# A change to a kernel

A Trainium2 kernel in raw Bass. Each change is traced through the code before it is run; then its result is given, and at the end why.

## The inputs

From the reference program:

~~~python
kernel_name = 'mk_xattn_ffn_d1_seqx_r4_475a6a'
~~~

The reference program's inputs, by name, type and shape:

~~~text
x: float32 [2, 512, 512]
ctx_2048: float32 [2, 1024, 512]
L0_xattn_q_w: float32 [512, 512]
L0_xattn_q_b: float32 [512]
L0_xattn_k_w: float32 [512, 512]
L0_xattn_k_b: float32 [512]
L0_xattn_v_w: float32 [512, 512]
L0_xattn_v_b: float32 [512]
L0_xattn_k_img_w: float32 [512, 512]
L0_xattn_k_img_b: float32 [512]
L0_xattn_v_img_w: float32 [512, 512]
L0_xattn_v_img_b: float32 [512]
L0_xattn_o_w: float32 [512, 512]
L0_xattn_o_b: float32 [512]
L0_xattn_norm_q_w: float32 [512]
L0_xattn_norm_k_w: float32 [512]
L0_xattn_norm_k_img_w: float32 [512]
L0_ffn_in_gamma: float32 [512]
L0_ffn_in_beta: float32 [512]
L0_ffn_agg_w: float32 [512, 512]
L0_ffn_agg_b: float32 [512]
L0_ffn_pn_gamma: float32 [512]
L0_ffn_pn_beta: float32 [512]
L0_ffn_d1_w: float32 [512, 2048]
L0_ffn_d1_b: float32 [2048]
L0_ffn_d2_w: float32 [2048, 512]
L0_ffn_d2_b: float32 [512]
L0_ffn_bc_w: float32 [512, 512]
L0_ffn_bc_b: float32 [512]
L0_ffn_gate_w: float32 [512, 512]
L0_ffn_gate_b: float32 [512]
L0_ffn_out_gamma: float32 [512]
L0_ffn_out_beta: float32 [512]
~~~

## The kernel

This version passes the check below. Parts that the changes do not touch are left out, as marked.

~~~python
from contextlib import ExitStack
import numpy as np
import concourse.bass as bass
from concourse import mybir
F32 = mybir.dt.float32
F32R = mybir.dt.float32r
ALU = mybir.AluOpType
ACT = mybir.ActivationFunctionType
AX = mybir.AxisListType
P = 128
D = 512
KC = D // P
NB = 2
TOK = 512
KEYS = 1024
IMG = 257
IMG_CHUNK = IMG // P
NH = 16
HD = D // NH
HPG = P // HD
NG = NH // HPG
QH = TOK // 2
NU = 2 * NB * NG
CH = KEYS // P
PAIRS = 6
NP = 4
ORDER = (3, 4, 5, 6, 7, 2, 0, 1)
N_ADDED = 5
HALF_1_DONE = 1 + max(ORDER.index(c) for c in range(4, 8))
NX = 4
XS = 6
# ... lines 32 to 39 stand in the diff
K_STEPS = 4
O_AT = ((38, 40), (67, 66), (101, 102))
EPS_LN = 1e-5
EPS = 1e-6
SCALE = 1.0 / float(np.sqrt(np.float32(HD)))
COLS = ['L0_xattn_q_b', 'L0_xattn_k_b', 'L0_xattn_k_img_b', 'L0_xattn_norm_q_w', 'L0_xattn_norm_k_w',
        'L0_xattn_norm_k_img_w', 'L0_xattn_v_b', 'L0_xattn_v_img_b', 'L0_ffn_in_gamma', 'L0_ffn_in_beta',
        'L0_ffn_pn_gamma', 'L0_ffn_pn_beta']
# ... lines 48 to 56 stand in the diff
def make_plan():
    plan = []
    add = lambda *e: plan.append(e)
    def proj(tile, ocs=range(KC)):
        kind = TILES[tile]
        for oc in ocs:
            for piece in range(2 if kind[0] == 'k' and kind[2] == 0 else 1):
                add('proj', tile, oc, piece)
    def v(b, chunks):
        for c in chunks:
            if c == IMG_CHUNK:
                add('vimg', b)
                add('vstore', b, c)
            add('v', b, c)
            add('vstore', b, c if c < IMG_CHUNK else c + 1)
    split = lambda name: add('split', SPLIT_OF[name])
    for kc in range(KC):
        add('split', 2 * kc)
        add('split', 2 * kc + 1)
        add('k01', kc)
    add('consts')
    split('c00')
    split('wki')
    proj(0)
    proj(1, (0,))
    split('wvi')
    proj(1, (1,))
    split('wv')
    add('sumsq', 0)
    proj(1, (2, 3))
    add('xstat', 1)
    add('xnorm', 1)
    for c in range(4):
        v(0, (c,))
        add('norm', 0, c)
        if c == 1:
            split('wq')
        if c == 1:
            add('sumsq', 1)
    v(0, (4,))
    add('xstat', 0)
# ... lines 98 to 146 left out
    before = {0: (('norm', 4, 1), ('load_v', 0), ('load_v', 1)), 1: (('sumsq', 5), ('norm', 4, 2)), 2: (('norm', 4, 3), ('norm', 5, 0)),
              3: (('norm', 5, 1), ('norm', 5, 2)), 4: (('norm', 5, 3), ('load_k', 2, 1), ('load', 2))}
    for c in range(CH):
# ... lines 150 to 155 left out
        if c == 5:
            add('shift', 0)
        if c == 6:
            add('spread', 0)
    ahead = 8 + LEAD
    extra, post = {}, {}
    def at(step, *e):
        extra.setdefault(step, []).append(e)
        if e[0] == 'ch_stat':
            post.setdefault(step, []).append(('ch_rstd', e[1]))
    def behind(step, *e):
        post.setdefault(step, []).append(e)
    def summed(step, *e):
        behind(step, *e)
        behind(step, 'ch_stat', e[1] + 3 if e[0] == 'ch_sum' else 2)
        at(step + 1, 'ch_rstd', e[1] + 3 if e[0] == 'ch_sum' else 2)
    at(67, 'ch_row')
    at(69, 'ch_stat', 0)
    at(70, 'ch_ln', 0)
    at(70, 'ch_stat', 1)
    at(71, 'ch_ln', 1)
    at(72, 'ch_turn', 0)
    for k in range(K_STEPS):
        s = 8 * (9 + k)
        if k == 0:
            summed(s + 1, 'ch_agg', 0)
        behind(s + 2, 'ch_ln', 2 + k)
        at(s + 3, 'ch_copy', 2 + k)
        at(s + 4, 'ch_turn', 1 + k)
        for kc in range(KC):
            at(s + 5, 'ch_d1', k, kc)
        at(s + 6, 'ch_gelu', k)
        at(s + 7, 'ch_hT', k)
        for m in range(KC):
            at(s + 8, 'ch_d2', k, m)
        if k < K_STEPS - 1:
            summed(s + 9, 'ch_sum', k)
        else:
            behind(s + 9, 'ch_sum', k)
            behind(s + 9, 'ch_copy', 3 + k)
    s = 8 * (9 + K_STEPS) + 2
    behind(s, 'ch_turn', 1 + K_STEPS)
    behind(s + 1, 'ch_bc')
    s += 4
    at(s, 'ch_spread', 0)
    at(s + 1, 'ch_spread', 1)
# ... lines 202 to 216 stand in the diff
                behind(O_AT[k][n], 'o', k, n)
            else:
                extra.setdefault(O_AT[k][n], []).insert(0, ('o', k, n))
    assert max(extra) < 8 * NU
    values = 0
    def loads(r):
        if r % 8 == 5 and r // 8 + 3 < NU:
            add('load_k', r // 8 + 3, 1)
        if r % 8 == 0 and r > 0 and r // 8 + 2 < NU:
            add('load', r // 8 + 2)
        if r % 8 == 1 and r // 8 + 1 < NU and r > 8:
            add('load_v', r // 8 + 1)
    def value_products(end):
        nonlocal values
        while values < end:
            add('PV', values)
            values += 1
            if values % 8 == 0:
                u = values // 8 - 1
                if u not in FOLDED or values // 8 in PAIRED:
                    add('sums', u)
                add('attn', u)
                if u not in FOLDED and values // 8 not in PAIRED:
                    add('attn_log', u)
                    add('attn_exp', u)
    def fillers(r):
        if r == 2:
            add('late', r)
        elif r == 10:
            add('phase2')
        elif r % 8 == 7 and 2 <= r // 8 < XS + 2:
            add('bias', r // 8 - 2)
        elif r in LATE_AT:
            add('late', 3 + LATE_AT.index(r))
        for e in extra.get(r, []):
            plan.append(e)
    def maxima(t):
        if t % 8 == 0 and t // 8 <= NU:
            add('maxes', t // 8 - 1)
        if t < 8 * NU:
            add('S1', t)
    r = 0
    while r < 8 * NU + 2:
        t = r + ahead
        if r // 8 in PAIRED:
            add('S2', r)
            if r % 8 == 2 and r > 8:
                add('attn_log', r // 8 - 1)
            loads(r)
            maxima(t)
            maxima(t + 1)
            add('S2', r + 1)
            if r % 8 == 2 and r > 8:
                add('attn_exp', r // 8 - 1)
            loads(r + 1)
            if t % 8 == 0 and t <= 8 * NU:
                add('shift', t // 8 - 1)
                add('spread', t // 8 - 1)
            value_products(r)
            fillers(r)
            fillers(r + 1)
            if r % 8 == 4 and r > 8:
                add('weigh', r // 8 - 1)
            plan += post.get(r, []) + post.get(r + 1, [])
            r += 2
            continue
        if r < 8 * NU:
            add('S2', r)
            if t % 8 == 1 and t <= 8 * NU + 1:
                add('shift', t // 8 - 1)
            loads(r)
        value_products(min(r, 8 * NU))
        if r % 8 == 1 and r // 8 - 1 in FOLDED:
            add('sums', r // 8 - 1)
            add('attn_log', r // 8 - 1)
        if r % 8 == 2 and r // 8 - 1 in FOLDED:
            add('attn_exp', r // 8 - 1)
        if t % 8 == 0 and t // 8 <= NU:
            add('maxes', t // 8 - 1)
        fillers(r)
        if r % 8 == (3 if r // 8 - 1 in FOLDED else 1) and 8 < r < 8 * NU:
            add('weigh', r // 8 - 1)
        if t < 8 * NU:
            add('S1', t)
        if t % 8 == 1 and t <= 8 * NU + 1:
# ... lines 302 to 308 stand in the diff
TILE_TOKENS = (0, 1, 1, 0, 1, 0)
PIECES = [(n, kc) for kc in range(KC) for n in ('c01', 'wk')]
SPLITS = [n for n, kc in PIECES] + ['c00', 'wki', 'wvi', 'wv', 'wq', 'c10', 'c11a', 'c11b']
SPLIT_OF = {n: i for i, n in enumerate(SPLITS)}
JOBS = {'xT': 'dve', 'proj': 'act', 'sumsq': 'act', 'v': 'act', 'vimg': 'act', 'shift': 'shift', 'o': 'dve',
        'ch_turn': 'dve', 'ch_agg': 'act', 'ch_d1': 'dve', 'ch_hT': 'act', 'ch_d2': 'act', 'ch_sum': 'act',
        'ch_bc': 'dve', 'ch_spread': 'dve', 'f_turn': 'dve', 'f_gate': 'dve'}
PV_BANK = 3
SUM_BANK = 6
SHARED_BANK = 7
def build(nc, T, out):
    plan = make_plan()
    jobs = [e for e in plan if e[0] in JOBS and not (e[0] in ('ch_d1', 'ch_d2') and e[2] < KC - 1)
            and not (e[0] == 'f_gate' and e[2] == 0)]
    for n, e in enumerate(plan):
        if e[0] in ('ch_d1', 'ch_d2', 'f_gate') and e[2] == 0:
            end = plan.index((e[0], e[1], 1 if e[0] == 'f_gate' else KC - 1))
            within = [x for x in plan[n:end] if x[0] in JOBS and x[:2] != e[:2]]
            assert not within, within
    job_at = {e: n for n, e in enumerate(jobs)}
    in_plan = {e: n for n, e in enumerate(plan)}
    last_v = job_at[('v', 1, CH - 1)]
    n_s1 = sum(in_plan[e] < in_plan[('S1', 0)] for e in jobs)
    bank_of = [n % 8 if n < n_s1 else SHARED_BANK if n > last_v or e[0] == 'shift' else 3 + (n - n_s1) % 4 for n, e in enumerate(jobs)]
    for n, e in enumerate(jobs):
        if e[0] == 'ch_d1' or e[0] == 'ch_turn' and 1 <= e[1] <= K_STEPS:
            bank_of[n] = SUM_BANK
    tile_bank = {n: n % 3 for n in range(2 * (8 + LEAD))}
    tile_after = {n: ('tile', n - 3) for n in range(3, 2 * (8 + LEAD))}
    job_after = {}
    free = [SHARED_BANK, 0, 1, 2]
    user = {SHARED_BANK: ('job', job_at[('shift', 0)])}
    user.update({n % 3: ('tile', n) for n in range(2 * (8 + LEAD) - 3, 2 * (8 + LEAD))})
    step = 0
    def take(banks, who):
        bank = next(b for b in free if b in banks)
        free.remove(bank)
        free.append(bank)
        was, user[bank] = user[bank], who
        return bank, was
    for e in plan:
        if e[0] == 'S2':
            step = e[1]
        paired = step // 8 in PAIRED
        if e[0] == 'S1' and e[1] >= 8 + LEAD:
            for n in (2 * e[1], 2 * e[1] + 1):
                tile_bank[n], tile_after[n] = take((0, 1, 2, SHARED_BANK) if paired else (0, 1, 2), ('tile', n))
        elif e in job_at and job_at[e] > last_v and bank_of[job_at[e]] != SUM_BANK and e != ('shift', 0):
            n = job_at[e]
            late = in_plan[e] > in_plan[('S1', 8 * NU - 1)] and (n - 1 in job_after or e[0].startswith('f_'))
            bank_of[n], job_after[n] = take((0, 1, 2, SHARED_BANK) if paired or late else (SHARED_BANK,), ('job', n))
    def adds_before(u):
        return sum(N_ADDED - 1 + (v in FOLDED) for v in range(u))
    def emptied(n):
        eng = JOBS[jobs[n][0]]
        return eng, sum(JOBS[e[0]] == eng for e in jobs[:n + 1])
# ... lines 365 to 382 left out
    with ctx:
        base = (nc.sbuf_base + 63) // 64 * 64
        KB_ = 1024
# ... lines 386 to 443 left out
        wbuf = sb("wbuf", [P, KC, D], F32, rest)
        o = rest + 8 * KB_
        chx = sb("chx", [32, D], F32, o)
        th = sb("th", [32, D], F32, o + 2 * KB_)
        hb = sb("hb", [P, D], F32, o + 4 * KB_)
        hT = sb("hT", [P, KC, P], F32, o + 6 * KB_)
        tT = sb("tT", [P, KC, 32], F32, o + 8 * KB_)
        x2e = sb("x2e", [P, 8 - XS, D], F32, arena)
        x2n = sb("x2n", [P, NX, D], F32, arena + 4 * KB_)
        wg = sb("wg", [P, KC, D], F32, arena + 65 * KB_)
        gbias = sb("gbias", [P, D], F32R, arena + 12 * KB_)
        onesr = sb("onesr", [P, P], F32R, arena + 14 * KB_)
        xTt = sb("xTt", [P, 2, 2, KC, P], F32R, arena + 24 * KB_)
        g_parts = sb("g_parts", [P, 2, KC, D], F32R, arena + 73 * KB_)
        zt = sb("zt", [P, NX, D], F32, arena + 16 * KB_)
        attT = sb("attT", [P, NG, QH], F32, rest + 16 * KB_ + 512)
        bcb1 = sb("bcb1", [P, D], F32, rest + 20 * KB_ + 512)
        x2s = sb("x2s", [P, XS, D], F32, rest + 22 * KB_ + 512)
        def residual(f):
            return x2s[:, f, :] if f < XS else x2e[:, f - XS, :]
        psum = ctx.enter_context(nc.psum_tensor("psum", [P, 8, 512], F32))
        score2 = psum[:, 4:6, :].rearrange("p b n -> p (b n)")
        kscr = nc.dram_tensor("kscr", (2, NB, D, KEYS), F32).ap()
        iscr = nc.dram_tensor("iscr", (4 * HPG, HPG, KEYS), F32).ap()
        qscr = nc.dram_tensor("qscr", (2, 2, D, NB * QH), F32).ap()
        vscr = nc.dram_tensor("vscr", (NB, CH + 1, P, D), F32).ap()
        def sem(name):
            return ctx.enter_context(nc.semaphore(name))
        const_loaded = sem("const_loaded")
        rows_loaded = sem("rows_loaded")
        ind_copied = sem("ind_copied")
        ind_placed = [sem(f"ind_placed{i}") for i in range(3)]
        x_loaded = [sem(f"x_loaded{i}") for i in range(2)]
        piece_loaded = [sem(f"piece_loaded{i}") for i in range(len(PIECES))]
        in_loaded = {n: sem("loaded_" + n) for n in SPLITS[len(PIECES):]}
        hi_done = sem("hi_done")
        lo_done = sem("lo_done")
        x_mean = sem("x_mean")
        x_rstd = sem("x_rstd")
        xn_done = sem("xn_done")
        xhi_done = sem("xhi_done")
        job_done = sem("job_done")
        shift_written = sem("shift_written")
        sums_done = sem("sums_done")
        emptied_by = {'act': sem("emptied_by_act"), 'dve': sem("emptied_by_dve"), 'shift': shift_written}
        sumsq_added = sem("sumsq_added")
        rms_done = sem("rms_done")
        norm_done = sem("norm_done")
        hl_stored = [sem(f"hl_stored{i}") for i in range(2)]
        v_stored = [sem(f"v_stored{i}") for i in range(4)]
        q_loaded = [sem(f"q_loaded{i}") for i in range(3)]
        k_loaded = [[sem(f"k{half}_loaded{i}") for i in range(3)] for half in range(2)]
        v_loaded = [sem(f"v_loaded{i}") for i in range(2)]
        s1_done = sem("s1_done")
        max_done = sem("max_done")
        negm_done = sem("negm_done")
        negm_order = sem("negm_order")
        s2_done = sem("s2_done")
        exp2_done = sem("exp2_done")
        pv_done = sem("pv_done")
        pv_emptied = sem("pv_emptied")
        sum_logged = sem("sum_logged")
        rsum_done = sem("rsum_done")
        added_done = sem("added_done")
        attn_mult = sem("attn_mult")
        attn_done = sem("attn_done")
        act_order = sem("act_order")
        dve_order = sem("dve_order")
        pool_order = sem("pool_order")
        qw_ready = sem("qw_ready")
        ones_ready = sem("ones_ready")
        res_loaded, res2_loaded = sem("res_loaded"), sem("res2_loaded")
        res_ready = sem("res_ready")
        late_loaded = {n: sem("loaded_" + n) for n in ('wg', 'd1', 'd2')}
        wo_loaded, w_loaded = sem("wo_loaded"), sem("w_loaded")
        chx_zero = sem("chx_zero")
        row_loaded = sem("row_loaded")
        ch_stats = sem("ch_stats")
        ch_rstd = sem("ch_rstd")
        ch_summed = sem("ch_summed")
        ch_norm = sem("ch_norm")
        gelu_in = sem("gelu_in")
        gelu_done = sem("gelu_done")
        tb_ready = sem("tb_ready")
        f_stats = sem("f_stats")
        f_rstd = sem("f_rstd")
        x2_stats = sem("x2_stats")
        x2_rstd = sem("x2_rstd")
        x2_terms = sem("x2_terms")
        g_hi, g_lo, gbias_ready = sem("g_hi"), sem("g_lo"), sem("gbias_ready")
        xt_hi = sem("xt_hi")
        x2n_done, x2n_last = sem("x2n_done"), sem("x2n_last")
        z_exp = sem("z_exp")
        gate_done = sem("gate_done")
        mix_done = sem("mix_done")
        x2b_ready = sem("x2b_ready")
        out_ready = sem("out_ready")
        out_stored = sem("out_stored")
        pieces_before = [sum(len(pieces(t)) for t in range(n)) * KC for n in range(7)]
        def stores_of(tiles):
            return 16 * (4 * tiles // 2)
        def v_stores(slot, chunks):
            return 16 * ((chunks - slot + 3) // 4)
        n_const, n_rows = 2, 1 + 3 + 4 + 2
        tok_of = {('k', 0, 0): 'c00', ('k', 0, 1): 'c01', ('k', 1, 0): 'c10', ('k', 1, 1): 'c11b'}
        def last_job(test):
            return max(n for n, e in enumerate(jobs) if test(e))
        last_q = [last_job(lambda e: e[0] == 'proj' and e[1] == 3 - h) for h in range(2)]
        def split_parts(i):
            name = SPLITS[i]
            if i < len(PIECES):
                kc = PIECES[i][1]
                if name == 'wk':
                    return w_in['wk'][:, kc, :], w_parts['wk'][:, 0, kc, :], w_parts['wk'][:, 1, kc, :], piece_loaded[i]
                return c_in['c01'][:, kc, :], token_parts[0][:, 0, kc, :], token_parts[0][:, 1, kc, :], piece_loaded[i]
            if name[0] == 'w':
                return w_in[name][:], w_parts[name][:, 0], w_parts[name][:, 1], in_loaded[name]
            if name[:3] == 'c11':
                kc = slice(0, 2) if name[3] == 'a' else slice(2, 4)
                return c_in['c11'][:, kc, :], token_parts[0][:, 0, kc, :], token_parts[0][:, 1, kc, :], in_loaded[name]
            return c_in[name][:], token_parts[1][:, 0], token_parts[1][:, 1], in_loaded[name]
        last_k = last_job(lambda e: e[0] == 'proj')
        def ctx_of(name):
            c0 = int(name[1]) * KEYS + int(name[2]) * 512
            return T['ctxT'].rearrange("(k p) n -> p k n", p=P)[:, :, c0:c0 + 512]
        def x2n_of(f):
            return (x2n_done, f + 1) if f < XS else (x2n_last, f - XS + 1)
        block = ctx.enter_context(nc.Block())
        @block.sync
        def _(sp):
            x_t = T['x'].rearrange("b (q p) d -> p b q d", p=P)
            def load_w(name):
                sp.dma_start(w_in[name][:], T[name].rearrange("(k p) n -> p k n", p=P)).then_inc(in_loaded[name], 16)
            def load_c(name):
                sp.dma_start(c_in[name][:], ctx_of(name)).then_inc(in_loaded[name], 16)
# ... lines 579 to 592 left out
            for i, n in enumerate(('d2_b', 'agg_b', 'bc_b')):
# ... lines 594 to 607 left out
            def vstore(b, c):
                i = (CH + 1) * b + c
                n = job_at[('vimg', b)] if c == IMG_CHUNK else job_at[('v', b, c - (c > IMG_CHUNK))]
                sp.wait_ge(emptied_by['act'], emptied(n)[1])
# ... lines 612 to 681 left out
            def ch_row():
                sp.wait_ge(emptied_by['dve'], emptied(job_at[('o', 1, 1)])[1])
# ... lines 684 to 686 left out
            def f_out(f):
# ... lines 688 to 691 left out
            steps = {'norm': norm, 'vstore': vstore, 'load_k': load_k, 'load_q': load_q, 'load': load, 'load_v': load_v, 'phase2': phase2,
                     'ch_row': ch_row, 'f_out': f_out}
            for e in plan:
                if e[0] in steps:
                    steps[e[0]](*e[1:])
            sp.wait_ge(out_stored, 16 * 8)
        @block.tensor
        def _(pe):
            def open_bank(n):
# ... lines 701 to 703 left out
                elif m is not None:
                    eng, count = emptied(m)
                    pe.wait_ge(emptied_by[eng], count)
# ... lines 707 to 730 left out
            def proj(tile, oc, piece):
# ... lines 732 to 737 left out
                if oc == 0 and piece == 0:
                    if kind[0] == 'q':
                        pe.wait_ge(emptied_by['dve'], emptied(job_at[('xT', kind[1], 3)])[1])
# ... lines 741 to 765 left out
            def bank_before_attention(bank):
                eng, count = emptied(before_in_bank(bank, last_v + 1))
                pe.wait_ge(emptied_by[eng], count)
            def S1(t):
# ... lines 770 to 776 left out
                for qt in range(2):
# ... lines 778 to 782 left out
                    else:
                        eng, count = emptied(tile_after[n][1])
                        pe.wait_ge(emptied_by[eng], count)
                    pe.matmul(psum[:, tile_bank[n], :], qst[0:96, slot, jj, qt * P:(qt + 1) * P],
                              kst[0:96, slot, jj, half * 512:(half + 1) * 512], start=True, stop=True).then_inc(s1_done, 1)
            def S2(r):
# ... lines 789 to 794 left out
                if c == 0:
                    pe.wait_ge(shift_written, u + 1)
# ... lines 797 to 847 left out
            def shift(u):
                ps = open_bank(job_at[('shift', u)])
# ... lines 850 to 863 left out
            def ch_turn(i):
                ps = open_bank(job_at[('ch_turn', i)])
                src = chx
                if i == 1 + K_STEPS:
                    pe.wait_ge(emptied_by['act'], emptied(job_at[('ch_sum', K_STEPS - 1)])[1])
# ... lines 869 to 884 left out
            def ch_d1(k, kc):
                ps = psum[:, SUM_BANK, :]
                if kc == 0:
                    open_bank(job_at[('ch_d1', k, KC - 1)])
                    pe.wait_ge(attn_done, 9 + k)
                    pe.wait_ge(emptied_by['dve'], emptied(job_at[('ch_turn', 1 + k)])[1])
# ... lines 891 to 894 left out
                                   start=(kc == 0), stop=(kc == KC - 1))
                if kc == KC - 1:
                    mm.then_inc(job_done, 1)
            def ch_hT(k):
                ps = open_bank(job_at[('ch_hT', k)])
                pe.wait_ge(gelu_done, k + 1)
                for m in range(4):
                    mm = pe.transpose(ps[:, m * P:(m + 1) * P], hb[:, m * P:(m + 1) * P], ident[:, :])
                mm.then_inc(job_done, 1)
            def ch_d2(k, j):
                ps = psum[:, SHARED_BANK, :]
                if j == 0:
                    open_bank(job_at[('ch_d2', k, KC - 1)])
                    pe.wait_ge(emptied_by['act'], emptied(job_at[('ch_hT', k)])[1])
                    if k == 0:
                        pe.wait_ge(late_loaded['d2'], 64)
                for m in range(4):
                    mm = pe.matmul(ps[32 * m:32 * m + 32, :], hT[:, m, 32 * j:32 * j + 32], d2[:, 4 * j + m, :],
                                   start=(j == 0), stop=(j == 3))
                if j == KC - 1:
                    mm.then_inc(job_done, 1)
            def ch_sum(k):
                ps = open_bank(job_at[('ch_sum', k)])
                pe.wait_ge(emptied_by['act'], emptied(job_at[('ch_d2', k, KC - 1)])[1])
                pe.wait_ge(rows_loaded, 16 * n_rows)
                pe.matmul(ps[0:32, :], sel[:, :], hb[:, :], start=True, stop=True).then_inc(job_done, 1)
            def ch_bc():
                ps = open_bank(job_at[('ch_bc',)])
                pe.wait_ge(w_loaded, 16 * 3)
                thin(ps, wbuf)
            def ch_spread(b):
                ps = open_bank(job_at[('ch_spread', b)])
                pe.wait_ge(emptied_by['dve'], emptied(job_at[('ch_bc',)])[1])
                pe.matmul(ps, ident[0:32, b:b + 1].to_broadcast([32, P]), chx[:, :], start=True, stop=True).then_inc(job_done, 1)
            def f_turn(f):
                ps = open_bank(job_at[('f_turn', f)])
                pe.wait_ge(*x2n_of(f))
                for kc in range(KC):
                    mm = pe.transpose(ps[:, kc * P:(kc + 1) * P], x2n[:, f % NX, kc * P:(kc + 1) * P], ident[:, :])
                mm.then_inc(job_done, 1)
            def f_gate(f, half):
                ps = psum[:, bank_of[job_at[('f_gate', f, 1)]], :]
                if half == 0:
                    open_bank(job_at[('f_gate', f, 1)])
                    pe.wait_ge(emptied_by['dve'], emptied(job_at[('f_turn', f)])[1])
                    if f == 0:
                        pe.wait_ge(gbias_ready, 1)
                    pe.matmul(ps, onesr[:, :], gbias[:, :], start=True, stop=False)
                if f == 0:
                    pe.wait_ge(g_lo, 2 * half + 2)
                for kc in (2 * half, 2 * half + 1):
                    for a, b in ((0, 0), (0, 1), (1, 0)):
                        mm = pe.matmul(ps, xTt[:, f % 2, a, kc, :], g_parts[:, b, kc, :], start=False, stop=(kc == KC - 1 and a == 1))
                if half == 1:
                    mm.then_inc(job_done, 1)
            steps = {'k01': k01, 'xT': xT, 'proj': proj, 'sumsq': sumsq, 'v': v, 'vimg': vimg, 'S1': S1, 'S2': S2, 'PV': PV,
                     'sums': sums, 'shift': shift, 'o': o, 'ch_turn': ch_turn, 'ch_agg': ch_agg, 'ch_d1': ch_d1, 'ch_hT': ch_hT,
                     'ch_d2': ch_d2, 'ch_sum': ch_sum, 'ch_bc': ch_bc, 'ch_spread': ch_spread, 'f_turn': f_turn,
                     'f_gate': f_gate}
            for e in plan:
                if e[0] in steps:
                    steps[e[0]](*e[1:])
        @block.scalar
        def _(act):
            for kc in range(KC):
                act.dma_start(w_in['wk'][:, kc, :], T['wk'][kc * P:(kc + 1) * P, :]).then_inc(piece_loaded[2 * kc + 1], 16)
            def late_ctx():
                act.wait_ge(job_done, last_q[0] + 1)
                for name, kc in (('c11a', slice(0, 2)), ('c11b', slice(2, 4))):
                    act.dma_start(c_in['c11'][:, kc, :], ctx_of('c11')[:, kc, :]).then_inc(in_loaded[name], 16)
            links = [0]
            def link(ins):
                links[0] += 1
                ins.then_inc(act_order, 1)
                act.wait_ge(act_order, links[0])
            def rstd(dst, var, eps):
                link(act.activation(dst, var, ACT.Ln, bias=eps))
                return act.activation(dst, dst, ACT.Exp, scale=-0.5)
            def split(i):
                src, hi, _, loaded = split_parts(i)
                act.wait_ge(loaded, 16)
                if SPLITS[i] == 'c10':
                    act.wait_ge(job_done, last_q[1] + 1)
                act.activation(hi, src, ACT.Copy).then_inc(hi_done, 1)
            def xstat(h):
                act.wait_ge(x_mean, 2 - h)
                rstd(rs[:, 4 * h:4 * h + 4], mv[:, 4 * h:4 * h + 4, 1], epsln[:, 0:1]).then_inc(x_rstd, 1)
            def xT(h, n):
# ... lines 983 to 987 left out
            def proj(tile, oc, piece):
# ... lines 989 to 1001 left out
                act.activation(sq4[:, oc, k0:k1], src, ACT.Square, bias=b).then_inc(emptied_by['act'], 1)
            def sumsq(tile):
# ... lines 1004 to 1008 left out
                n = emptied(job)[1]
                act.activation(r, psum[:, bank_of[job], :], ACT.Ln, bias=epsf[:, 0:1]).then_inc(emptied_by['act'], 1)
                act.wait_ge(emptied_by['act'], n)
                act.activation(r, r, ACT.Exp, scale=-0.5).then_inc(rms_done, 1)
            def fill_vbuf(i, job, scale):
# ... lines 1014 to 1016 left out
                act.activation(vbuf[:, i % 4, :], psum[:, bank_of[job], :], ACT.Copy, scale=scale).then_inc(emptied_by['act'], 1)
# ... lines 1018 to 1047 left out
            def spread(u):
                slot = pair_slot(u, 0)[0]
                job = job_at[('shift', u)]
                rows_of = slice(96, 96 + 4 * HPG)
                act.wait_ge(job_done, job + 1)
                act.copy(qst[rows_of, slot:slot + 2].rearrange("p a b n -> p (a b) n"),
                         psum[rows_of, bank_of[job], 0:QH].rearrange("p (o n) -> p o n", o=1).to_broadcast([4 * HPG, 4, QH])).then_inc(shift_written, 1)
# ... lines 1055 to 1057 left out
            def ch_copy(i):
                act.wait_ge(ch_summed, K_STEPS) if i == 2 + K_STEPS else act.wait_ge(ch_norm, i + 1)
                act.copy(th[:, :], psum[0:32, bank_of[raw_row_job(i)], :]).then_inc(emptied_by['act'], 1)
            def ch_hT(k):
                job = job_at[('ch_hT', k)]
                act.wait_ge(job_done, job + 1)
                act.copy(hT[:].rearrange("p k n -> p (k n)"), psum[:, bank_of[job], :]).then_inc(emptied_by['act'], 1)
            def ch_d2(k, j):
# ... lines 1066 to 1069 left out
                act.copy(hb[:, :], psum[:, bank_of[job], :]).then_inc(emptied_by['act'], 1)
# ... lines 1071 to 1074 left out
            def f_terms():
                act.wait_ge(x2_stats, XS)
                rstd(xterms[:, 0, 0:XS], mv[:, 0:XS, 1], epsln[:, 0:1]).then_inc(x2_rstd, 1)
            def x_stat(f):
                act.wait_ge(x2_stats, f + 1)
                rstd(xterms[:, 0, f:f + 1], mv[:, f, 1:2], epsln[:, 0:1]).then_inc(x2_rstd, 1)
            def f_norm(f):
# ... lines 1082 to 1086 left out
            def f_turn(f):
                job = job_at[('f_turn', f)]
                act.wait_ge(job_done, job + 1)
                if f == 0:
                    act.wait_ge(gbias_ready, 1)
                act.copy(xTt[:, f % 2, 0].rearrange("p k n -> p (k n)"), psum[:, bank_of[job], :]).then_inc(xt_hi, 1)
            def g_split(kc):
                act.wait_ge(late_loaded['wg'], 16)
                act.activation(g_parts[:, 0, kc, :], wg[:, kc, :], ACT.Copy).then_inc(g_hi, 1)
            def f_exp(f):
                z = zt[:, f % NX, :]
                act.wait_ge(emptied_by['dve'], emptied(job_at[('f_gate', f, 1)])[1])
                act.activation(z, z, ACT.Exp, scale=-1.0).then_inc(z_exp, 1)
            def f_sig(f):
# ... lines 1101 to 1104 left out
            def f_stat2(f):
# ... lines 1106 to 1109 left out
            steps = {'late_ctx': late_ctx, 'split': split, 'xstat': xstat, 'xT': xT, 'proj': proj, 'sumsq': sumsq, 'v': v, 'vimg': vimg, 'attn': attn,
                     'S2': S2, 'ch_rstd': ch_rstd_of, 'ch_gelu': ch_gelu, 'ch_copy': ch_copy, 'ch_hT': ch_hT, 'ch_d2': ch_d2, 'f_terms': f_terms, 'f_norm': f_norm, 'f_turn': f_turn, 'g_split': g_split,
                     'f_exp': f_exp, 'f_sig': f_sig, 'f_stat2': f_stat2, 'x_stat': x_stat,
                     'spread': spread, 'attn_log': attn_log, 'attn_exp': attn_exp}
            for e in plan:
                if e[0] in steps:
                    steps[e[0]](*e[1:])
        @block.vector
        def _(dve):
# ... lines 1119 to 1145 left out
            def split(i):
                src, hi, lo, _ = split_parts(i)
                dve.wait_ge(hi_done, i + 1)
                dve.tensor_tensor(lo, src, hi, ALU.subtract).then_inc(lo_done, 1)
# ... lines 1150 to 1158 left out
            def xnorm(h):
                dve.wait_ge(x_mean, 2 - h)
                dve.wait_ge(x_rstd, 2 - h)
                for n in range(4):
                    i = 4 * h + n
                    dve.tensor_scalar(xin[:, i, :], xin[:, i, :], mv[:, i, 0:1], rs[:, i:i + 1], ALU.subtract, ALU.mult)\
                       .then_inc(xn_done, 1)
            def xT(h, n):
# ... lines 1167 to 1171 left out
                dve.tensor_tensor(dst[:, 1, :, cols], src, dst[:, 0, :, cols], ALU.subtract).then_inc(emptied_by['dve'], 1)
            def norm(tile, oc):
# ... lines 1174 to 1183 left out
                dve.tensor_tensor(hl[:, n % 2, 1, :], x, hl[:, n % 2, 0, :], ALU.subtract).then_inc(norm_done, 1)
# ... lines 1185 to 1197 left out
            def maxes(u):
# ... lines 1199 to 1207 left out
                with nc.allow_low_precision(reason="the difference of two f32 values is exact here; it is stored as the low part"):
                    dve.tensor_reduce(negm[:, :, 96 + 2 * HPG:96 + 4 * HPG], negp[:], AX.X, ALU.add).then_inc(negm_done, 1)
            def weigh(u):
# ... lines 1211 to 1221 left out
            def o(k, n):
# ... lines 1223 to 1226 left out
                dve.tensor_tensor(residual(f), psum[:, bank_of[job], :], residual(f), ALU.add).then_inc(emptied_by['dve'], 1)
                dve.wait_ge(emptied_by['dve'], emptied(job)[1])
# ... lines 1229 to 1237 left out
            def ch_ln(i):
                dve.wait_ge(ch_stats, i + 1)
                dve.wait_ge(ch_rstd, i + 1)
                dve.tensor_scalar(chx[:, :], chx[:, :] if i < 2 else raw_row(i), cmv[0:32, 0:1], crs[0:32, 0:1], ALU.subtract, ALU.mult)\
                   .then_inc(ch_norm, 1)
            def ch_turn(i):
# ... lines 1244 to 1252 left out
                ins.then_inc(emptied_by['dve'], 1)
# ... lines 1254 to 1259 left out
                job = job_at[('ch_agg', 0)]
                dve.wait_ge(job_done, job + 1)
                link(gather(raw_row(2), bank_of[job], 32))
            def ch_d1(k, kc):
                if kc < KC - 1:
                    return
                job = job_at[('ch_d1', k, KC - 1)]
                dve.wait_ge(job_done, job + 1)
                dve.tensor_tensor(hb[:, :], psum[:, bank_of[job], :], d1b[:, :], ALU.add).then_inc(gelu_in, 1)
                dve.wait_ge(gelu_in, k + 1)
                dve.engine_nop().then_inc(emptied_by['dve'], 1)
            def ch_sum(k):
                job = job_at[('ch_sum', k)]
                dve.wait_ge(tb_ready, k + 1)
                dve.wait_ge(job_done, job + 1)
                dve.tensor_tensor(raw_row(3 + k), raw_row(3 + k), th[:, :], ALU.add).then_inc(ch_summed, 1)
                dve.wait_ge(ch_summed, k + 1)
            def ch_bc():
                job = job_at[('ch_bc',)]
                dve.wait_ge(job_done, job + 1)
                gather(chx, bank_of[job], 64).then_inc(emptied_by['dve'], 1)
            def ch_spread(b):
                job = job_at[('ch_spread', b)]
                dve.wait_ge(job_done, job + 1)
                dve.tensor_copy((bcb0, bcb1)[b][:, :], psum[:, bank_of[job], :]).then_inc(emptied_by['dve'], 1)
            def f_terms():
                tiles = slice(0, XS)
                dve.wait_ge(x2_rstd, 1)
                dve.scalar_tensor_tensor(xterms[:, 1, tiles], mv[:, tiles, 0], -1.0, xterms[:, 0, tiles], ALU.mult, ALU.mult).then_inc(x2_terms, 1)
            def f_gate(f, half):
                if half == 0:
                    return
                job = job_at[('f_gate', f, 1)]
                if f >= NX:
                    dve.wait_ge(out_ready, f - NX + 1)
                dve.wait_ge(job_done, job + 1)
                z = zt[:, f % NX, :]
                dve.tensor_scalar(z, psum[:, bank_of[job], :], -41.0, None, ALU.max).then_inc(emptied_by['dve'], 1)
            def g_bias():
                dve.wait_ge(job_done, job_at[('ch_d1', K_STEPS - 1, KC - 1)] + 1)
                dve.memset(onesr[:, :].bitcast(F32), 1.0)
# ... lines 1301 to 1310 stand in the diff
                                  xTt[:, f % 2, 0].rearrange("p k n -> p (k n)"), ALU.subtract).then_inc(emptied_by['dve'], 1)
            def x_norm(f):
                dve.wait_ge(x2_rstd, f - XS + 2)
                dve.wait_ge(mix_done, f - NX + 1)
                dve.tensor_scalar(x2n[:, f % NX, :], residual(f), mv[:, f, 0:1], xterms[:, 0, f:f + 1], ALU.subtract, ALU.mult)\
                   .then_inc(x2n_last, 1)
            def f_mix(f):
                if f not in MIX_DVE:
                    return
                h, b, _ = unit(NG * (f // 2))
                z = zt[:, f % NX, :]
                dve.wait_ge(gate_done, f + 1)
                dve.wait_ge(*x2n_of(f))
                link(dve.tensor_tensor(z, z, (bcb0, bcb1)[b][:, :], ALU.mult))
                link(dve.tensor_tensor(z, z, x2n[:, f % NX, :], ALU.add))
            def f_stat2(f):
                if f not in MIX_DVE:
                    dve.wait_ge(mix_done, f + 1 - sum(m < f for m in MIX_DVE))
                stats(zt[:, f % NX, :], fst[:, f % 2, :], fmv[:, f % 2, :]).then_inc(f_stats, 1)
            def f_out(f):
                z = zt[:, f % NX, :]
                dve.wait_ge(f_stats, f + 1)
                link(dve.scalar_tensor_tensor(z, z, fmv[:, f % 2, 0:1], rows[:, R_OG, :], ALU.subtract, ALU.mult))
                dve.wait_ge(f_rstd, f + 1)
                dve.wait_ge(x2b_ready, f + 1)
                dve.scalar_tensor_tensor(residual(f), z, frs[:, f % 2:f % 2 + 1], residual(f), ALU.mult, ALU.add).then_inc(out_ready, 1)
# ... lines 1337 to 1343 stand in the diff
                    steps[e[0]](*e[1:])
        @block.gpsimd
        def _(pool):
            links = [0]
            def link(ins):
                links[0] += 1
                ins.then_inc(pool_order, 1)
                pool.wait_ge(pool_order, links[0])
            for dst, src in ((colp[:], T['cols']), (ident[:, :], T['ident'])):
                pool.dma_start(dst, src).then_inc(const_loaded, 16)
            pool.dma_start(iscr, T['ind']).then_inc(ind_copied, 16)
            def sumsq(tile):
                for oc in range(1, KC):
                    pool.wait_ge(emptied_by['act'], emptied(job_at[('proj', tile, oc, len(pieces(tile)) - 1)])[1])
                    if oc == 1 and tile >= 1:
                        pool.wait_ge(job_done, job_at[('sumsq', tile - 1)] + 1)
                    first = sq4[:, 0, :] if oc == 1 else ssum[:, :]
                    pool.tensor_tensor(ssum[:, :], first, sq4[:, oc, :], ALU.add).then_inc(sumsq_added, 1)
                    if oc < KC - 1:
                        pool.wait_ge(sumsq_added, (KC - 1) * tile + oc)
            def load_res(f):
                h, b, _ = unit(NG * (f // 2))
                pool.dma_start(residual(f), T['x'][b, (2 * h + f % 2) * P:(2 * h + f % 2 + 1) * P, :]).then_inc(res2_loaded, 16)
            def add_o_bias(f):
                pool.tensor_tensor(residual(f), residual(f), rows[:, R_O, :], ALU.add).then_inc(res_ready, 1)
            def ch_hT(k):
                if k == K_STEPS - 1:
                    pool.wait_ge(job_done, job_at[('ch_d1', k, KC - 1)] + 1)
                    for f in range(XS, 8):
                        load_res(f)
            def ch_sum(k):
                if k == K_STEPS - 1:
                    pool.wait_ge(job_done, job_at[('ch_d2', k, KC - 1)] + 1)
                    pool.dma_start(wg[:], T['wg'].rearrange("(k p) n -> p k n", p=P)).then_inc(late_loaded['wg'], 16)
            def res2():
                load_w(4)
                pool.wait_ge(res2_loaded, 16 * (8 - XS))
                for f in range(XS, 8):
                    add_o_bias(f)
            def load_w(i):
                name, reader = (None, ('agg', ('o', 1, 0)), ('wo', ('ch_agg', 0)), ('bc', ('o', 2, 1)), ('wo', ('ch_bc',)))[i]
# ... lines 1385 to 1391 left out
            def PV(r):
                u, c = r // 8, r % 8
                if c == N_ADDED + 2 and u in FOLDED:
# ... lines 1395 to 1402 left out
                    for n, pair in enumerate((pair0, pair1)):
# ... lines 1404 to 1433 left out
            def ch_d1(k, kc):
                if kc > 0:
                    return
                pool.wait_ge(emptied_by['act'], emptied(raw_row_job(2 + k))[1])
# ... lines 1438 to 1441 left out
            def f_norm(f):
                pool.wait_ge(*x2n_of(f))
                pool.tensor_tensor(residual(f), residual(f), rows[:, R_OB, :], ALU.add).then_inc(x2b_ready, 1)
            def f_mix(f):
# ... lines 1446 to 1450 left out
                if f < 2:
                    pool.wait_ge(emptied_by['dve'], emptied(job_at[('ch_spread', 1)])[1])
                link(pool.tensor_tensor(z, z, (bcb0, bcb1)[b][:, :], ALU.mult))
                pool.tensor_tensor(z, z, x2n[:, f % NX, :], ALU.add).then_inc(mix_done, 1)
            steps = {'sumsq': sumsq, 'late': late, 'bias': bias, 'ch_hT': ch_hT, 'ch_sum': ch_sum, 'res2': res2, 'ch_d1': ch_d1, 'ch_ln': ch_ln, 'o': o, 'PV': PV, 'f_norm': f_norm,
                     'f_mix': f_mix, 'x_norm': f_norm}
            for e in plan:
                if e[0] in steps:
                    steps[e[0]](*e[1:])
# ... lines 1460 to 1489 left out
~~~

## The check

Each version is built for the chip and then run in the instruction-level simulator with its race detector on. The run must end, and the outputs must be finite and agree with the reference within bounds. A version can fail by a data race, a semaphore race, a deadlock, NaN or inf, wrong values, a read of memory that it has not written, or a refusal by the build. The simulator fills memory that was never written with NaN and refuses most reads of bytes that still belong to an earlier tile. The race detector takes semaphore waits and drains, with what follows from them, as order. Queue order serves between TensorE's matmuls and transposes, except in the row-tile case below; on another engine it does not order a compute instruction's write after an earlier compute instruction's read, whatever the distance. It also counts as data races, when nothing orders them, two engines on one PSUM bank and 32-partition quadrant, reads included; two matmuls from different row tiles of one tiling mode into one bank and quadrant; and two Pool instructions in which different Q7 cores both read or both write the same 16 partitions, the cores being counted from each operand's start partition. A wait on an engine's compute instruction covers its earlier compute instructions. Most reads of SBUF or PSUM bytes last written under another tensor's name are refused, padding included.

## Change 1, to the kernel above

~~~diff
--- before.py
+++ after.py
@@ -32,8 +32,8 @@
 FOLDED = range(0, 7)
 LATE_AT = (21, 29, 37, 45, 53, 61, 65, 69)
 MIX_DVE = (7,)
-MIX_LATE = (0, 0, 0, 0, 0)
-F_AT = (110, 114, 117, 120, 124)
+F_AT = ((110, 111, 112, 113, 114, 115, 116, 116, 118, 119), (112, 115, 116, 117, 118, 119, 120, 120, 122, 123),
+        (116, 119, 120, 121, 122, 123, 124, 124, 126), (120, 123, 124, 125, 126), (124,))
 LEAD = 4
 PAIRED = range(0, 8)
 HID = 2048
@@ -48,9 +48,10 @@
 QB, KB, KIB, NQ, NK, NKI, VB, VIB, ING, INB, PNG, PNB = range(len(COLS))
 ROWS = ['L0_xattn_o_b', 'L0_ffn_gate_b', 'L0_ffn_out_gamma', 'L0_ffn_out_beta']
 R_O, R_GATE, R_OG, R_OB = range(4)
-TAIL = [('f_norm', 5), ('f_gate', 4, 0), ('f_gate', 4, 1), ('f_turn', 5), ('weigh', NU - 1), ('f_exp', 4), ('f_sig', 4), ('f_stat2', 3), ('f_out', 3),
-        ('o', 3, 0), ('f_mix', 4), ('x_stat', 6), ('x_norm', 6), ('o', 3, 1), ('f_turn', 6), ('x_stat', 7), ('x_norm', 7), ('f_stat2', 4),
-        ('f_gate', 5, 0), ('f_gate', 5, 1), ('f_exp', 5), ('f_sig', 5), ('f_mix', 5), ('f_turn', 7), ('f_out', 4),
+TAIL = [('f_norm', 5), ('f_exp', 3), ('f_sig', 3), ('f_turn', 4), ('f_mix', 3), ('weigh', NU - 1), ('f_low', 4), ('f_stat2', 3), ('f_out', 2), ('f_out', 3),
+        ('f_gate', 4, 0), ('f_gate', 4, 1), ('f_turn', 5), ('o', 3, 0), ('f_exp', 4), ('f_sig', 4), ('f_low', 5),
+        ('x_stat', 6), ('x_norm', 6), ('f_mix', 4), ('o', 3, 1), ('f_turn', 6), ('f_low', 6), ('x_stat', 7), ('x_norm', 7), ('f_stat2', 4),
+        ('f_gate', 5, 0), ('f_gate', 5, 1), ('f_exp', 5), ('f_sig', 5), ('f_mix', 5), ('f_turn', 7), ('f_low', 7), ('f_out', 4),
         ('f_gate', 6, 0), ('f_gate', 6, 1), ('f_exp', 6), ('f_sig', 6), ('f_mix', 6), ('f_stat2', 5),
         ('f_gate', 7, 0), ('f_gate', 7, 1), ('f_exp', 7), ('f_sig', 7), ('f_out', 5), ('f_stat2', 6), ('f_mix', 7), ('f_stat2', 7),
         ('f_out', 6), ('f_out', 7)]
@@ -202,15 +203,14 @@
     at(s, 'res2')
     for kc in range(KC):
         at(s - 2 + kc, 'g_split', kc)
+        at(s - 1 + kc, 'g_low', kc)
     at(s - 4, 'g_bias')
-    at(s, 'f_terms')
-    for f in range(5):
-        s = F_AT[f]
-        for n, e in ((1, ('f_norm', f)), (2, ('f_turn', f)), (3, ('f_gate', f, 0)), (4, ('f_gate', f, 1)),
-                     (5, ('f_exp', f)), (6, ('f_sig', f)), (6 + MIX_LATE[f], ('f_mix', f)), (8, ('f_stat2', f)), (9, ('f_out', f))):
-            if s + n < 8 * NU - 1:
-                older = extra.setdefault(s + n, [])
-                older.insert(1 if e == ('f_gate', f, 1) and older[:1] == [('f_gate', f, 0)] else 0, e)
+    at(109, 'f_terms')
+    for f, steps in enumerate(F_AT):
+        for e, step in zip((('f_norm', f), ('f_turn', f), ('f_low', f), ('f_gate', f, 0), ('f_gate', f, 1),
+                            ('f_exp', f), ('f_sig', f), ('f_mix', f), ('f_stat2', f), ('f_out', f)), steps):
+            older = extra.setdefault(step, [])
+            older.insert(1 if older and older[0][0] == 'f_gate' else 0, e)
     for k in range(3):
         for n in range(2):
             if (k, n) == (2, 0):
@@ -302,7 +302,7 @@
             add('spread', t // 8 - 1)
         plan += post.get(r, [])
         r += 1
-    plan += TAIL
+    plan += [e for e in TAIL if e not in plan]
     assert len(plan) == len(set(plan))
     return plan
 TILES = [('k', 0, 1), ('k', 0, 0), ('q', 1), ('q', 0), ('k', 1, 0), ('k', 1, 1)]
@@ -1301,10 +1301,10 @@
                 link(dve.tensor_scalar(gbias[:, :], rows[:, R_GATE, :], 1.0 / 64, None, ALU.mult))
                 dve.scalar_tensor_tensor(gbias[64:P, :], rows[64:P, R_GATE, :], 1.0 / 64, gbias[64:P, :], ALU.mult, ALU.subtract)\
                    .then_inc(gbias_ready, 1)
-            def g_split(kc):
+            def g_low(kc):
                 dve.wait_ge(g_hi, kc + 1)
                 dve.tensor_tensor(g_parts[:, 1, kc, :], wg[:, kc, :], g_parts[:, 0, kc, :], ALU.subtract).then_inc(g_lo, 1)
-            def f_turn(f):
+            def f_low(f):
                 job = job_at[('f_turn', f)]
                 dve.wait_ge(xt_hi, f + 1)
                 dve.tensor_tensor(xTt[:, f % 2, 1].rearrange("p k n -> p (k n)"), psum[:, bank_of[job], :],
@@ -1337,7 +1337,7 @@
             steps = {'consts': consts, 'split': split, 'xstat': xstat, 'xnorm': xnorm, 'xT': xT, 'norm': norm, 'S1': S1, 'maxes': maxes, 'weigh': weigh,
                      'o': o, 'ch_stat': ch_stat, 'ch_ln': ch_ln, 'ch_turn': ch_turn, 'ch_agg': ch_agg,
                      'ch_d1': ch_d1, 'ch_sum': ch_sum, 'ch_bc': ch_bc,
-                     'ch_spread': ch_spread, 'f_terms': f_terms, 'f_gate': f_gate, 'g_bias': g_bias, 'g_split': g_split, 'f_turn': f_turn,
+                     'ch_spread': ch_spread, 'f_terms': f_terms, 'f_gate': f_gate, 'g_bias': g_bias, 'g_low': g_low, 'f_low': f_low,
                      'f_stat2': f_stat2, 'f_out': f_out, 'x_norm': x_norm, 'f_mix': f_mix}
             for e in plan:
                 if e[0] in steps:
~~~

### Trace

1. The diff, in order.
 - `F_AT` becomes per-event step tables and `MIX_LATE` goes. This moves f_norm, f_turn, f_low, f_gate, f_exp, f_sig, f_mix, f_stat2 and f_out.
 - `TAIL` is reordered and lists `f_low` 4 to 7 as their own events.
 - `g_low` is added at s-1+kc, `f_terms` is fixed at step 109, and the insertion rule changes to index 1 behind an `f_gate`, else index 0.
 - `plan += TAIL` becomes a filter on events already planned.
 - On the vector engine `g_split` is renamed `g_low` and `f_turn` is renamed `f_low`. Semaphores: g_hi, g_lo, xt_hi, emptied_by['dve']. Buffers: g_parts, wg, xTt. The PSUM bank is that of the f_turn job.
 - The vector `steps` table follows the new names.

2. Plan integrity. With NU = 2*2*4 = 16, steps run to 127, and the largest step in `F_AT` is 126, so `assert max(extra) < 8 * NU` holds. Tiles 0 and 1 have ten entries each, ending in f_out at 119 and 123. Tile 2 has nine, so f_out 2 is left to `TAIL`, where it stands. Tile 3 ends at f_gate(3,1), and f_exp, f_sig, f_mix, f_stat2 and f_out 3 are in `TAIL`. Tile 4 has only f_norm, and the rest is in `TAIL`. No event is missing or doubled.

3. Can another job fall between f_gate halves and trip `assert not within`? The halves are at 113/114, 117/118, 121/122 and 125/126. At 118, f_stat2 0 is in the list first, then ('f_gate',1,1) goes to index 0. The shift for t = 129 falls at r = 117, but `add('shift', ...)` comes after S1, past the fillers. Does that put it between ('f_gate',1,0) at 117 and ('f_gate',1,1) at 118? The printed unpaired branch reads `fillers(r)`, weigh, `S1`, then `if t % 8 == 1 and t <= 8 * NU + 1:` with its body `add('spread', t // 8 - 1)`. The shift itself is added near the top, `add('S2', r)` / `if t % 8 == 1 and t <= 8 * NU + 1:` / `add('shift', t // 8 - 1)`, before fillers. The late block shows only spread, which is not a JOBS name. The assertion passes.

4. g_low. `g_split` on the scalar engine is at 108..111, and g_low is at 109..112. `dve.wait_ge(g_hi, kc + 1)` covers each kc, and f_gate(0,·) waits for g_lo 2 and then 4. All four g_low stand before step 113. This closes.

5. Who counts the emptying of an f_turn bank? `JOBS` still has 'f_turn': 'dve', and `emptied(n)` returns `sum(JOBS[e[0]] == eng for e in jobs[:n + 1])`. That is a count in the order of the jobs in the plan, where f_turn stands. The increment `.then_inc(emptied_by['dve'], 1)` now comes from `f_low`, at its own later place. The counts agree only if no other vector job lies between f_turn f and f_low f.

6. Tile 0: f_turn is at 111 and f_low at 112. What else is in `extra[111]`? After the K_STEPS loop, s = 8*(9+4)+2 = 106, then `s += 4` gives 110. `at(s, 'ch_spread', 0)` is step 110 and `at(s + 1, 'ch_spread', 1)` is step 111. So extra[111] is [ch_spread 1, g_split 3, g_low 2] before the loop over `F_AT`. The head is not an f_gate, so ('f_turn', 0) is inserted at index 0. Plan: f_turn 0, ch_spread 1, g_split 3, g_low 2, and at 112 f_norm 1, f_low 0, g_low 3. A vector job, ch_spread 1, does lie between.

7. Which banks do these two take? Step 111 has 111 // 8 = 13, outside `PAIRED`. `late` needs a place after ('S1', 127), which is issued at r = 127 - 12 = 115, so it is false. Both call `take((SHARED_BANK,), ...)` and get bank 7. Nothing between them takes bank 7, so `job_after` of ch_spread 1 is ('job', f_turn 0).

8. Let E be the count of vector jobs before f_turn 0 (ch_spread 0 included). emptied(f_turn 0) = E+1 and emptied(ch_spread 1) = E+2. On the tensor engine, `ch_spread(1)` calls `open_bank`, whose printed tail is `eng, count = emptied(m)` and `pe.wait_ge(emptied_by[eng], count)`, that is, dve ≥ E+1. Its selection lines are left out, but step 7 names the job that must be recorded for reuse of bank 7.

9. On the vector engine, after ch_spread 0 the semaphore stands at E. In plan order it then meets ch_spread 1: `dve.wait_ge(job_done, job + 1)`, which needs the tensor engine's ch_spread 1 matmul. That matmul waits for E+1. The only increment to E+1 is either this same ch_spread 1 copy or f_low 0 behind it in the vector stream. Neither can run. Could another engine increment emptied_by['dve']? Every printed increment of it sits in the vector block. The cycle is closed.

10. A second place independent of `open_bank`. In `TAIL` the order is f_gate(4,1), f_turn 5, o(3,0), ..., f_low 5. With G the count after f_gate 4, emptied(f_turn 5) = G+1 and emptied(o(3,0)) = G+2. The vector `o` increments to G+1 and then runs `dve.wait_ge(emptied_by['dve'], emptied(job)[1])`, a wait for G+2. That increment belongs to f_low 5, later on the same engine. The vector engine waits for itself for ever. o(3,1) has f_turn 5 and f_low 5 behind it and would be consistent alone.

11. Other tiles: f_turn 1 (115) to f_low 1 (116), 2 (119/120) and 3 (123/124) have no vector f_gate between them (those are at 114, 118, 122, 126). The mismatch is limited to tiles 0 and 5. Before step 111, does anything race? f_norm 0 at 110 goes ahead under the printed semaphores, and f_turn 0 waits for x2n_done. The omitted lines of f_norm are not judged.

12. Weighing: the cycle at step 111 is met first and holds on every schedule, and the self-wait at o(3,0) would stop the run even without it. A data race on the earlier accesses is only possible in unseen lines. The forecast is a run that stops with the tensor and vector engines waiting on each other.

Verdict before the run: it deadlocks (chance of passing: 3 in 100).

### Result

The version deadlocked.

~~~text
DeadlockException: Deadlock detected!
simulate(): machine quiescent with 18 timeline(s) still parked — deadlock:
  core 0 I-3801: parked on SemWait { wait: SyncWait { sync_type: semaphore, id: 134, ant_name: Some("emptied_by_dve"), wait_mode: sem_ge_imm, wait_value: Some(27), wait_reg: None }, receive_overhead_ns: 12 }
  core 0 I-499: parked on SemWait { wait: SyncWait { sync_type: semaphore, id: 161, ant_name: Some("pv_done"), wait_mode: sem_ge_imm, wait_value: Some(112), wait_reg: None }, receive_overhead_ns: 0 }
  core 0 I-5371: parked on SemWait { wait: SyncWait { sync_type: semaphore, id: 159, ant_name: Some("s2_done"), wait_mode: sem_ge_imm, wait_value: Some(225), wait_reg: None }, receive_overhead_ns: 8 }
  core 0 I-6849: parked on SemWait { wait: SyncWait { sync_type: semaphore, id: 130, ant_name: Some("job_done"), wait_mode: sem_ge_imm, wait_value: Some(112), wait_reg: None }, receive_overhead_ns: 7 }
[cut]
~~~

## Trying a fix

Steps 5 to 9 found it. With a likely eight xT jobs, six o, six ch_turn, four ch_d1, ch_bc and ch_spread 0 make E = 26, so 27 on emptied_by_dve is f_turn 0's count, awaited before ch_spread 1. Step 10's f_low 5 is the same slip; reordering the counts alone would leave step 9's bank cycle.

~~~diff
--- before.py
+++ after.py
@@ -33,5 +33,5 @@
 LATE_AT = (21, 29, 37, 45, 53, 61, 65, 69)
 MIX_DVE = (7,)
-F_AT = ((110, 111, 112, 113, 114, 115, 116, 116, 118, 119), (112, 115, 116, 117, 118, 119, 120, 120, 122, 123),
+F_AT = ((110, 111, 111, 113, 114, 115, 116, 116, 118, 119), (112, 115, 116, 117, 118, 119, 120, 120, 122, 123),
         (116, 119, 120, 121, 122, 123, 124, 124, 126), (120, 123, 124, 125, 126), (124,))
 LEAD = 4
@@ -50,5 +50,5 @@
 R_O, R_GATE, R_OG, R_OB = range(4)
 TAIL = [('f_norm', 5), ('f_exp', 3), ('f_sig', 3), ('f_turn', 4), ('f_mix', 3), ('weigh', NU - 1), ('f_low', 4), ('f_stat2', 3), ('f_out', 2), ('f_out', 3),
-        ('f_gate', 4, 0), ('f_gate', 4, 1), ('f_turn', 5), ('o', 3, 0), ('f_exp', 4), ('f_sig', 4), ('f_low', 5),
+        ('f_gate', 4, 0), ('f_gate', 4, 1), ('f_turn', 5), ('f_low', 5), ('o', 3, 0), ('f_exp', 4), ('f_sig', 4),
         ('x_stat', 6), ('x_norm', 6), ('f_mix', 4), ('o', 3, 1), ('f_turn', 6), ('f_low', 6), ('x_stat', 7), ('x_norm', 7), ('f_stat2', 4),
         ('f_gate', 5, 0), ('f_gate', 5, 1), ('f_exp', 5), ('f_sig', 5), ('f_mix', 5), ('f_turn', 7), ('f_low', 7), ('f_out', 4),
~~~

At step 111 f_low 0 now stands ahead of ch_spread 1 on the vector engine, and f_low 5 ahead of o(3,0), so increments follow the job order for every tile. That f_low 0 is also listed ahead of f_turn 0 is harmless, since the two names run on different engines. No count changes. The risk left is a race or reused buffer in the earlier schedule that the deadlock hid, resting on left-out lines. Chance of passing: 82 in 100.

The patched version passed the check.

The run confirms that the two moved f_low entries end the deadlock and that no hidden race shows in the simulator; the patched version was not run on a chip. It cures the fault. It gives up f_low 0 running behind ch_spread 1, and f_low 5 behind o(3,0). The f_low 5 move was not tested alone. The eight xT jobs were a guess at left-out lines, which the printed 27 agrees with.

## Why change 1 failed

The rule comes from the code: each engine runs its steps in plan order, `emptied(n)` counts in job order, and a bank's next job waits for its last reader. So the increments of one engine's `emptied_by` semaphore have to come in the order of the jobs that this engine empties, if a wait for `emptied(n)` is to mean that job n's bank is empty. Before the change, the vector engine emptied the bank under the `f_turn` entry itself, so the increment stood where the job was counted. A chip would hang too (not run), since the waits are unsatisfiable; the Trainium skill's hang-debugging page names unsatisfiable waits as a cause of hangs.

The trace in hindsight. The forecast was right and by the true cause. Steps 6 to 9 decided it. Step 9 rested partly on the left-out head of `open_bank`; the parked wait for 27 on `emptied_by_dve`, the count of f_turn 0, agrees with it. Step 6 has one false order, "[ch_spread 1, g_split 3, g_low 2]": g_low 2 is appended in the kc = 2 trip and g_split 3 in the kc = 3 trip, so the list is ch_spread 1, g_low 2, g_split 3. That changes nothing in the cycle. Step 3 first says that `add('shift', ...)` comes after S1, past the fillers; that is false, and the same step corrects it: the unpaired branch adds the shift right after S2, before the fillers. Step 10's self-wait at o(3,0) follows from the printed lines but was not reached; the patched version lacks it, since f_low 5 now stands before o(3,0).

To carry over. When the instruction that frees a bank becomes its own plan entry, check that counts derived from job order still match that engine's order of increments, and that no later job on the same bank stands before the freeing entry in that engine's stream.
